# A change to a kernel

A Trainium2 kernel in raw Bass for eight cores. Each change is traced through the code before it is run; then its result is given, and at the end why.

## The inputs

From the reference program:

~~~python
kernel_name = 'mk_seq_postln_d1_jaxref_1024_1702a1'
def setup_inputs(seed: int = 0):
    np.random.seed(seed)
    _w = jnp.asarray
    def _L0_attn_setup():
        import jax, jax.numpy as jnp
        import numpy as np
        NUM_HEADS = 16
        key = jax.random.key(seed)
        ks = jax.random.split(key, 5)
        B, L, D = (2, 2048, 1024)
        x = jax.random.normal(ks[0], (B, L, D), dtype=jnp.float32)
        s = 1.0 / np.sqrt(D)
        Wqkv_w = jax.random.normal(ks[1], (3 * D, D), dtype=jnp.float32) * s
        Wqkv_b = jax.random.normal(ks[2], (3 * D,), dtype=jnp.float32) * 0.01
        out_w = jax.random.normal(ks[3], (D, D), dtype=jnp.float32) * s
        out_b = jax.random.normal(ks[4], (D,), dtype=jnp.float32) * 0.01
        return {'x': x, 'Wqkv_w': Wqkv_w, 'Wqkv_b': Wqkv_b, 'out_w': out_w, 'out_b': out_b}
    _L0_attn_in = _L0_attn_setup()
    def _L0_ffn_setup():
        import jax, jax.numpy as jnp
        import numpy as np
        DIM = 1024
        HIDDEN = 3072
        SCALE = 1.0 / 127.0
        def _dequant(w_int, dtype):
            return w_int.astype(dtype) * jnp.asarray(SCALE, dtype)
        key = jax.random.key(seed)
        k_x, k_g, k_u, k_d = jax.random.split(key, 4)
        x = jax.random.normal(k_x, (4, 2048, DIM), dtype=jnp.float32)
        w_gate = jax.random.randint(k_g, (HIDDEN, DIM), -127, 128, dtype=jnp.int32)
        w_up = jax.random.randint(k_u, (HIDDEN, DIM), -127, 128, dtype=jnp.int32)
        w_down = jax.random.randint(k_d, (DIM, HIDDEN), -127, 128, dtype=jnp.int32)
        return {'x': x, 'w_gate': w_gate, 'w_up': w_up, 'w_down': w_down}
    _L0_ffn_in = _L0_ffn_setup()
    _d = {
        "L0_attn_x": _L0_attn_in["x"],
        "L0_attn_Wqkv_w": _L0_attn_in["Wqkv_w"],
        "L0_attn_Wqkv_b": _L0_attn_in["Wqkv_b"],
        "L0_attn_out_w": _L0_attn_in["out_w"],
        "L0_attn_out_b": _L0_attn_in["out_b"],
        "L0_ffn_w_gate": _L0_ffn_in["w_gate"],
        "L0_ffn_w_up": _L0_ffn_in["w_up"],
        "L0_ffn_w_down": _L0_ffn_in["w_down"],
    }
    _x0 = _d["L0_attn_x"]
    _d["L0_attn_x"] = jax.random.normal(jax.random.fold_in(jax.random.key(seed), 1), (16, 2048, 1024), dtype=_x0.dtype)
    del _x0
    return _d
~~~

## The kernel

This version passes the check below.

~~~python
import contextlib
import numpy as np
import concourse.bass as bass
import concourse.mybir as mybir
from concourse.bass_utils import run_bass_kernel_spmd
F32 = mybir.dt.float32
BF16 = mybir.dt.bfloat16
I32 = mybir.dt.int32
AF = mybir.ActivationFunctionType
ALU = mybir.AluOpType
P = 128
D = 1024
DC = D // P
H3 = 3072
H3C = H3 // P
HEADS = 16
L = 2048
SEQS = 2
CHUNKS = SEQS * L // P
TILES = CHUNKS // 4
SCALE_K = 0.125
SQ = 1.0 / 127.0
EPS = 1e-5
SC, YO, ST, TR = 2, 4, 6, 7
SEMAPHORES = (
    "const", "cols", "vb", "ob", "wo0", "wo1", "xf0", "xf1", "xr0", "xr1", "tm0", "tm1", "fm0", "fm1",
    "wqk0", "wqk1", "wqk2", "wqk3", "wqk4", "wqk5", "wqk6", "wqk7", "wv0", "wv1",
    "cv2", "cv3", "cv4", "cv5", "cvd",
    "pair0", "pair1", "pair2", "pair3", "pair4", "pair5",
    "wd0", "wd1", "wd2", "wd3", "wd4", "wd5", "wd6",
    "lf0", "lf1", "lt0", "lt1", "lt2", "lt3", "out0", "out1", "out2",
    "proj", "kev", "qev", "vev", "kscale", "sc", "mask", "y", "yev", "S", "Sev", "kT", "ktev",
    "op", "xob", "res", "sq", "mean", "var", "sqrt", "rstd", "ln", "x1T", "x1ev",
    "g", "u", "silu", "h", "dn",
)
def at_slot(h):
    return 8 * (h // 8) + 4 * (h % 2) + (h % 8) // 2
def s_evacs(G):
    return G - G // 16
def gu_bank(f, hc):
    if f == 0 and hc < 12:
        return 0
    return 4 * (f % 2) + 2 * (hc % 2)
def dn_bank(f, cc):
    side = f % 2 if cc >= 2 else 1 - f % 2
    return 4 * side + 2 * (cc % 2)
WD_LOADS = [(0, 4), (4, 8), (8, 12), (12, 16), (16, 19), (19, 21), (21, 24)]
WD_OF = [i for i, (a, b) in enumerate(WD_LOADS) for _ in range(a, b)]
def build_core_program():
    nc = bass.Bass("TRN2", target_bir_lowering=False, dynamic_dma_scratch_size=8192)
    x_h = nc.dram_tensor("x", [SEQS * L, D], F32, kind="ExternalInput").ap()
    xT_h = nc.dram_tensor("xT", [TILES, P, DC, 512], F32, kind="ExternalInput").ap()
    wqk_h = nc.dram_tensor("wqk", [8, P, DC * 256], F32, kind="ExternalInput").ap()
    wv_h = nc.dram_tensor("wv", [2, P, DC * 512], F32, kind="ExternalInput").ap()
    cols_h = nc.dram_tensor("cols", [P, 16], F32, kind="ExternalInput").ap()
    vb_h = nc.dram_tensor("vb", [1, D], F32, kind="ExternalInput").ap()
    wo_h = nc.dram_tensor("wo", [2, P, DC * 512], F32, kind="ExternalInput").ap()
    ob_h = nc.dram_tensor("ob", [1, D], F32, kind="ExternalInput").ap()
    wgu_h = nc.dram_tensor("wgu", [6, P, 8192], I32, kind="ExternalInput").ap()
    wd_h = nc.dram_tensor("wd", [P, H3C * D], I32, kind="ExternalInput").ap()
    out_h = nc.dram_tensor("out", [SEQS * L, D], F32, kind="ExternalOutput").ap()
    wgu_scr = nc.dram_tensor("wgu_scr", [4, P, 8192], BF16, kind="Internal").ap()
    wd_scr = nc.dram_tensor("wd_scr", [P, H3C * D], BF16, kind="Internal").ap()
    x1t_scr = nc.dram_tensor("x1t_scr", [CHUNKS, P, D], BF16, kind="Internal").ap()
    x1f_scr = nc.dram_tensor("x1f_scr", [CHUNKS, P, D], BF16, kind="Internal").ap()
    probe = nc.alloc_sbuf_tensor("_base_probe", [P, 4], F32)
    top = [nc.lookup_mloc(probe).addr]
    def put(name, shape, dtype, offset):
        return nc.alloc_sbuf_tensor_at(name, shape, dtype, offset=offset)
    def at(name, shape, dtype):
        o = (top[0] + 63) // 64 * 64
        n = 1
        for s in shape[1:]:
            n *= s
        top[0] = o + n * mybir.dt.size(dtype)
        return put(name, shape, dtype, o), o
    wqk, base = at("wqk_bf", [P, 8, DC, 256], BF16)
    wv, _ = at("wv_bf", [P, 2, DC, 512], BF16)
    pairs = [None, None]
    pairs += [put("wgu%d" % j, [P, 2, DC, 512], BF16, base + 16384 * (j - 2)) for j in (2, 3, 4)]
    pairs[0], _ = at("wgu0", [P, 2, DC, 512], BF16)
    pairs[1], _ = at("wgu1", [P, 2, DC, 512], BF16)
    wo, base = at("wo_bf", [P, 2, DC, 512], BF16)
    pairs.append(put("wgu5", [P, 2, DC, 512], BF16, base))
    qk0, h_base = at("qk0", [P, 16, 512], BF16)
    v0, _ = at("v0", [P, 4, D], BF16)
    h_fm = put("h_fm", [P, H3C, 512], BF16, h_base)
    v1, wd_base = at("v1", [P, 4, D], BF16)
    qk1, _ = at("qk1", [P, 16, 512], BF16)
    at_sb, _ = at("at_sb", [P, 2, HEADS, P], BF16)
    k_tm, _ = at("k_tm", [P, 2, D], BF16)
    y_fm, _ = at("y_fm", [P, DC, P], BF16)
    x1f, _ = at("x1f", [P, 2, D], BF16)
    S_sb, _ = at("S_sb", [P, 512], BF16)
    vb_bc, _ = at("vb_bc", [P, D], BF16)
    ob_bc, _ = at("ob_bc", [P, D], BF16)
    top[0] = wd_base + H3C * D * 2
    wd = put("wd_bf", [P, H3C, D], BF16, wd_base)
    qk, v = (qk0, qk1), (v0, v1)
    x_fm, base = at("x_fm", [P, 2, DC, 512], BF16)
    x1_fm = put("x1_fm", [P, 2, 4, DC, P], BF16, base)
    h1f, _ = at("h1f", [P, 3, D], F32)
    xr, base = at("xr", [P, 2, D], F32)
    x1_in = put("x1_in", [P, 4, D], BF16, base)
    x1_tm, _ = at("x1_tm", [P, 2, D], BF16)
    silu_s, _ = at("silu_s", [P, 2, 512], BF16)
    sqs, _ = at("sqs", [P, D], BF16)
    ident, _ = at("ident", [P, P], BF16)
    mask, _ = at("mask", [P, P], BF16)
    cols, _ = at("cols_sb", [P, 16], F32)
    ones, _ = at("ones", [1, P], BF16)
    zeros, _ = at("zeros", [1, 512], BF16)
    eps, _ = at("eps", [P, 1], F32)
    stats, _ = at("stats", [P, 3, 8], F32)
    assert top[0] <= 229376, top[0]
    ps = nc.alloc_psum_tensor("ps", [P, 8, 512], F32)
    tr = ps[:, TR, :].bitcast(BF16)
    mask8 = mask[:].unsqueeze(1).to_broadcast([P, 8, P])
    def two(b):
        return ps[:, b:b + 2, :].rearrange("p a n -> p (a n)")
    with contextlib.ExitStack() as ctx:
        sem = {n: ctx.enter_context(nc.semaphore(n)) for n in SEMAPHORES}
        block = ctx.enter_context(nc.Block())
        @block.tensor
        def _(e):
            def projection(T, idx):
                b = idx % 2
                if idx == 0:
                    e.wait_ge(sem["xf%d" % (T % 2)], 16 * (T // 2 + 1))
                if T > 0 and idx < 2:
                    e.wait_ge(sem["vev"], 8 * T - 1 + idx)
                if idx < 16:
                    i = idx // 2
                    oc = i if b else 8 + i
                    if idx >= 2:
                        e.wait_ge(sem["qev" if b else "kev"], 8 * T + i)
                    if T == 0 and i % 2 == 0:
                        e.wait_ge(sem["wqk%d" % (oc // 2)], 16)
                    for kc in range(DC):
                        ins = e.matmul(ps[:, b, :], wqk[:, oc // 2, kc, (oc % 2) * P:(oc % 2 + 1) * P],
                                       x_fm[:, T % 2, kc, :], start=(kc == 0), stop=(kc == DC - 1))
                else:
                    s, n2 = (idx - 16) // 2, idx % 2
                    if idx < 18:
                        e.wait_ge(sem["qev" if b else "kev"], 8 * T + 8)
                        if T == 0:
                            e.wait_ge(sem["wv%d" % n2], 16)
                    else:
                        e.wait_ge(sem["vev"], 8 * T + idx - 17)
                    for kc in range(DC):
                        ins = e.matmul(ps[:, b, :], x_fm[:, T % 2, kc, s * P:(s + 1) * P],
                                       wv[:, n2, kc, :], start=(kc == 0), stop=(kc == DC - 1))
                ins.then_inc(sem["proj"], 1)
            def gate(f, hc):
                n = 24 * f + hc
                b = gu_bank(f, hc)
                if hc == 0:
                    e.wait_ge(sem["lf%d" % (f % 2)], 16 * (f // 2 + 1))
                if f == 0 and hc % 4 == 0:
                    e.wait_ge(sem["pair%d" % (hc // 4)], 16)
                if f == 0 and hc == 0:
                    e.wait_ge(sem["vev"], 8 * TILES - 1)
                elif f == 0 and hc <= 12:
                    e.wait_ge(sem["silu"], hc)
                elif f == 0 and hc == 13:
                    e.wait_ge(sem["mask"], 2 * CHUNKS)
                elif hc < 2:
                    e.wait_ge(sem["res"], CHUNKS + 4 * (f - 1) + hc + 1)
                else:
                    e.wait_ge(sem["silu"], n - 1)
                for kc in range(DC):
                    ins = e.matmul(ps[:, b, :], pairs[hc // 4][:, 0, kc, (hc % 4) * P:(hc % 4 + 1) * P],
                                   x1_fm[:, f % 2, :, kc, :], start=(kc == 0), stop=(kc == DC - 1))
                ins.then_inc(sem["g"], 1)
            def up(f, hc):
                n = 24 * f + hc
                b = gu_bank(f, hc) + 1
                if f == 0 and hc == 0:
                    e.wait_ge(sem["vev"], 8 * TILES)
                elif f == 0 and hc <= 12:
                    e.wait_ge(sem["h"], hc)
                elif hc >= 2 and not (f == 0 and hc == 13):
                    e.wait_ge(sem["h"], n - 1)
                for kc in range(DC):
                    ins = e.matmul(ps[:, b, :], pairs[hc // 4][:, 1, kc, (hc % 4) * P:(hc % 4 + 1) * P],
                                   x1_fm[:, f % 2, :, kc, :], start=(kc == 0), stop=(kc == DC - 1))
                ins.then_inc(sem["u"], 1)
            def fill(G, k):
                T, idx = G // 4, 6 * (G % 4) + k
                if T < TILES - 1:
                    projection(T + 1, idx)
                elif idx % 2 == 0:
                    gate(0, idx // 2)
                else:
                    up(0, idx // 2)
            def scores(G, half):
                T, c = G // 4, G % 4
                if c == 0 and half == 0:
                    e.wait_ge(sem["kev"], 8 * T + 8)
                    e.wait_ge(sem["qev"], 8 * T + 8)
                if 2 * G + half > 0:
                    e.wait_ge(sem["mask"], 2 * G + half)
                for h in range(8 * half, 8 * half + 8):
                    r0, q = 64 * (h % 2), (h % 8) // 2
                    ins = e.matmul(ps[:, SC + h % 2, q * P:(q + 1) * P],
                                   qk[T % 2][r0:r0 + 64, 8 + h // 2, c * P:(c + 1) * P],
                                   qk[T % 2][r0:r0 + 64, h // 2, c * P:(c + 1) * P],
                                   start=(q == 0), stop=(q == 3), skip_group_check=True)
                ins.then_inc(sem["sc"], 1)
            def attend(G):
                T, c, g = G // 4, G % 4, G % 16
                e.wait_ge(sem["mask"], 2 * G + 2)
                e.wait_ge(sem["vev"], 8 * T + 2 * c + 2)
                if G > 0:
                    e.wait_ge(sem["res"], G)
                for h in range(HEADS):
                    r0, pair = 64 * (h % 2), h // 2
                    ins = e.matmul(ps[r0:r0 + 64, YO + pair // 4, (pair % 4) * P:(pair % 4 + 1) * P],
                                   v[T % 2][:, c, h * 64:(h + 1) * 64], at_sb[:, G % 2, at_slot(h), :],
                                   start=(pair % 4 == 0), stop=(g == 0), skip_group_check=True)
                if g > 0:
                    e.wait_ge(sem["Sev"], s_evacs(G))
                    for h in range(HEADS):
                        r0, pair = 64 * (h % 2), h // 2
                        ins = e.matmul(ps[r0:r0 + 64, YO + pair // 4, (pair % 4) * P:(pair % 4 + 1) * P],
                                       S_sb[r0:r0 + 64, pair * 64:(pair + 1) * 64],
                                       qk[T % 2][r0:r0 + 64, pair, c * P:(c + 1) * P],
                                       start=False, stop=True, skip_group_check=True)
                ins.then_inc(sem["y"], 1)
            def update_state(G):
                T, c, g = G // 4, G % 4, G % 16
                if g == 15:
                    return
                e.wait_ge(sem["ktev"], G + 1)
                if g == 0:
                    if G > 0:
                        e.wait_ge(sem["Sev"], s_evacs(G - 1))
                    e.matmul(ps[:, ST, :], ones[0:1, :], zeros[0:1, :], start=True, stop=True,
                             skip_group_check=True)
                for h in range(HEADS):
                    r0, pair = 64 * (h % 2), h // 2
                    ins = e.matmul(ps[r0:r0 + 64, ST, pair * 64:(pair + 1) * 64],
                                   k_tm[:, G % 2, h * 64:(h + 1) * 64], v[T % 2][:, c, h * 64:(h + 1) * 64],
                                   start=False, stop=(g == 14), skip_group_check=True)
                ins.then_inc(sem["S"], 1)
            def out_projection(G):
                e.wait_ge(sem["yev"], G + 1)
                for n2 in range(2):
                    if G == 0:
                        e.wait_ge(sem["wo%d" % n2], 16)
                    for kc in range(DC):
                        ins = e.matmul(ps[:, YO + n2, :], y_fm[:, kc, :], wo[:, n2, kc, :],
                                       start=(kc == 0), stop=(kc == DC - 1))
                ins.then_inc(sem["op"], 1)
            def k_transposes(G):
                T, c = G // 4, G % 4
                if c == 0:
                    e.wait_ge(sem["kev"], 8 * T + 8)
                if G > 2:
                    e.wait_ge(sem["x1ev"], G - 2)
                for fc in range(DC):
                    ins = e.transpose(tr[:, fc * P:(fc + 1) * P], qk[T % 2][:, 8 + fc, c * P:(c + 1) * P], ident[:])
                ins.then_inc(sem["kT"], 1)
            def x1_transposes(G):
                e.wait_ge(sem["ln"], G + 1)
                e.wait_ge(sem["ktev"], min(G + 3, CHUNKS))
                if G > 0:
                    e.wait_ge(sem["x1ev"], G)
                for fc in range(DC):
                    ins = e.transpose(tr[:, fc * P:(fc + 1) * P], x1_tm[:, G % 2, fc * P:(fc + 1) * P], ident[:])
                ins.then_inc(sem["x1T"], 1)
            def down(f, cc):
                b = dn_bank(f, cc)
                n = CHUNKS + 4 * f + cc
                if cc >= 2:
                    e.wait_ge(sem["h"], 24 * f + 21 + cc)
                elif f > 0:
                    e.wait_ge(sem["res"], n - 1)
                elif cc == 0:
                    e.wait_ge(sem["res"], CHUNKS)
                else:
                    e.wait_ge(sem["x1ev"], CHUNKS)
                    e.wait_ge(sem["Sev"], s_evacs(CHUNKS - 1))
                for hc in range(H3C):
                    if cc == 0:
                        e.wait_ge(sem["h"], 24 * f + hc + 1)
                        if f == 0:
                            e.wait_ge(sem["wd%d" % WD_OF[hc]], 16)
                    for n2 in range(2):
                        ins = e.matmul(ps[:, b + n2, :], h_fm[:, hc, cc * P:(cc + 1) * P],
                                       wd[:, hc, n2 * 512:(n2 + 1) * 512],
                                       start=(hc == 0), stop=(hc == H3C - 1))
                ins.then_inc(sem["dn"], 1)
            e.wait_ge(sem["const"], 7)
            for idx in range(24):
                projection(0, idx)
                if idx == 18:
                    scores(0, 0)
                if idx == 20:
                    scores(0, 1)
                if idx == 22:
                    k_transposes(0)
            for G in range(CHUNKS):
                more = G + 1 < CHUNKS
                if more:
                    scores(G + 1, 0)
                fill(G, 0)
                attend(G)
                update_state(G)
                fill(G, 1)
                if more:
                    scores(G + 1, 1)
                fill(G, 2)
                if more:
                    k_transposes(G + 1)
                fill(G, 3)
                out_projection(G)
                fill(G, 4)
                if G > 0:
                    x1_transposes(G - 1)
                fill(G, 5)
            for hc in range(12, H3C):
                gate(0, hc)
                up(0, hc)
                if hc == 13:
                    x1_transposes(CHUNKS - 1)
            for f in range(TILES):
                for hc in range(H3C if f else 0):
                    gate(f, hc)
                    up(f, hc)
                for cc in range(4):
                    down(f, cc)
        @block.vector
        def _(e):
            def q_evacuation(T, i):
                e.wait_ge(sem["proj"], 24 * T + 2 * i + 2)
                e.tensor_scalar(qk[T % 2][:, i, :], ps[:, 1, :], 1.0, cols[:, i:i + 1],
                                ALU.mult, ALU.add).then_inc(sem["qev"], 1)
            def v_evacuation(T, j):
                e.wait_ge(sem["proj"], 24 * T + 16 + j + 1)
                s, n2 = j // 2, j % 2
                e.tensor_tensor(v[T % 2][:, s, n2 * 512:(n2 + 1) * 512], ps[:, n2, :],
                                vb_bc[:, n2 * 512:(n2 + 1) * 512], ALU.add).then_inc(sem["vev"], 1)
            def hidden(f, hc):
                n = 24 * f + hc
                e.wait_ge(sem["silu"], n + 1)
                e.wait_ge(sem["u"], n + 1)
                e.tensor_tensor(h_fm[:, hc, :], silu_s[:, n % 2, :], ps[:, gu_bank(f, hc) + 1, :],
                                ALU.mult).then_inc(sem["h"], 1)
            def fill(G, k):
                T, idx = G // 4, 6 * (G % 4) + k
                if T == TILES - 1:
                    if idx % 2:
                        hidden(0, idx // 2)
                elif idx >= 16:
                    v_evacuation(T + 1, idx - 16)
                elif idx % 2:
                    q_evacuation(T + 1, idx // 2)
            def causal(G, half):
                e.wait_ge(sem["sc"], 2 * G + half + 1)
                e.tensor_tensor(at_sb[:, G % 2, 8 * half:8 * half + 8, :],
                                ps[:, SC:SC + 2, :].rearrange("p a (b q) -> p (a b) q", q=P),
                                mask8, ALU.mult).then_inc(sem["mask"], 1)
            def residual(G):
                e.wait_ge(sem["op"], G + 1)
                e.wait_ge(sem["xob"], G + 1)
                if G > 2:
                    e.wait_ge(sem["ln"], G - 2)
                e.scalar_tensor_tensor(h1f[:, G % 3, :], two(YO), 1.0, xr[:, G % 2, :], ALU.mult, ALU.add,
                                       accum_out=stats[:, G % 3, 0:1]).then_inc(sem["res"], 1)
            def residual2(f, cc):
                n = CHUNKS + 4 * f + cc
                q = 4 * f + cc
                e.wait_ge(sem["dn"], q + 1)
                e.wait_ge(sem["lt%d" % cc], 16 * (f + 1))
                if q > 2:
                    e.wait_ge(sem["out%d" % (n % 3)], 16 * (q // 3))
                else:
                    e.wait_ge(sem["ln"], n - 2)
                e.scalar_tensor_tensor(h1f[:, n % 3, :], two(dn_bank(f, cc)), SQ * SQ, x1_in[:, cc, :],
                                       ALU.mult, ALU.add,
                                       accum_out=stats[:, n % 3, 0:1]).then_inc(sem["res"], 1)
            def moments(n):
                st = stats[:, n % 3, :]
                e.wait_ge(sem["res"], n + 1)
                e.tensor_scalar_mul(st[:, 2:3], st[:, 0:1], -1.0 / (D * D)).then_inc(sem["mean"], 1)
                e.tensor_scalar_mul(st[:, 3:4], st[:, 0:1], -1.0 / D).then_inc(sem["mean"], 1)
                e.wait_ge(sem["mean"], 2 * n + 2)
                e.wait_ge(sem["sq"], n + 1)
                e.scalar_tensor_tensor(st[:, 4:5], st[:, 0:1], st[:, 2:3], st[:, 1:2],
                                       ALU.mult, ALU.add).then_inc(sem["var"], 1)
            def reciprocal(n):
                e.wait_ge(sem["sqrt"], n + 1)
                e.reciprocal(stats[:, n % 3, 6:7], stats[:, n % 3, 5:6]).then_inc(sem["rstd"], 1)
            def x1_evacuation(G):
                e.wait_ge(sem["x1T"], G + 1)
                if G > 1:
                    e.wait_ge(sem["fm%d" % (G % 2)], 16 * (G // 2))
                e.tensor_copy(x1f[:, G % 2, :], tr).then_inc(sem["x1ev"], 1)
            e.wait_ge(sem["cols"], 16)
            e.tensor_scalar_mul(cols[:, 8:16], cols[:, 8:16], SCALE_K).then_inc(sem["kscale"], 1)
            e.wait_ge(sem["const"], 7)
            for idx in range(24):
                if idx == 16:
                    e.wait_ge(sem["vb"], 16)
                if idx >= 16:
                    v_evacuation(0, idx - 16)
                elif idx % 2:
                    q_evacuation(0, idx // 2)
                if idx == 18:
                    causal(0, 0)
                if idx == 20:
                    causal(0, 1)
            for G in range(CHUNKS):
                more = G + 1 < CHUNKS
                if more:
                    causal(G + 1, 0)
                fill(G, 0)
                fill(G, 1)
                if more:
                    causal(G + 1, 1)
                fill(G, 2)
                fill(G, 3)
                residual(G)
                fill(G, 4)
                moments(G)
                if G > 0:
                    x1_evacuation(G - 1)
                reciprocal(G)
                fill(G, 5)
            for f in range(TILES):
                for hc in range(0 if f else 12, H3C):
                    hidden(f, hc)
                    if f == 0 and hc == 13:
                        x1_evacuation(CHUNKS - 1)
                    if f > 0 and hc == 1:
                        reciprocal(CHUNKS + 4 * f - 1)
                for cc in range(4):
                    residual2(f, cc)
                    moments(CHUNKS + 4 * f + cc)
                    if cc < 3 or f == TILES - 1:
                        reciprocal(CHUNKS + 4 * f + cc)
        @block.scalar
        def _(e):
            def k_evacuation(T, i):
                e.wait_ge(sem["proj"], 24 * T + 2 * i + 1)
                e.activation(qk[T % 2][:, 8 + i, :], ps[:, 0, :], AF.Identity, bias=cols[:, 8 + i:9 + i],
                             scale=SCALE_K).then_inc(sem["kev"], 1)
            def silu(f, hc):
                n = 24 * f + hc
                e.wait_ge(sem["g"], n + 1)
                if n > 1:
                    e.wait_ge(sem["h"], n - 1)
                e.activation(silu_s[:, n % 2, :], ps[:, gu_bank(f, hc), :], AF.Silu,
                             scale=SQ).then_inc(sem["silu"], 1)
            def fill(G, k):
                T, idx = G // 4, 6 * (G % 4) + k
                if idx % 2 == 0:
                    if T == TILES - 1:
                        silu(0, idx // 2)
                    elif idx < 16:
                        k_evacuation(T + 1, idx // 2)
            def square(n):
                e.wait_ge(sem["res"], n + 1)
                e.activation(sqs[:], h1f[:, n % 3, :], AF.Square, scale=1.0 / 32.0,
                             accum_out=stats[:, n % 3, 1:2]).then_inc(sem["sq"], 1)
            def root(n):
                e.wait_ge(sem["var"], n + 1)
                e.activation(stats[:, n % 3, 5:6], stats[:, n % 3, 4:5], AF.Sqrt,
                             bias=eps[:]).then_inc(sem["sqrt"], 1)
            def k_tokens(G):
                e.wait_ge(sem["kT"], G + 1)
                e.activation(k_tm[:, G % 2, :], tr, AF.Copy).then_inc(sem["ktev"], 1)
            e.wait_ge(sem["kscale"], 1)
            e.wait_ge(sem["const"], 7)
            for idx in range(0, 16, 2):
                k_evacuation(0, idx // 2)
            k_tokens(0)
            for G in range(CHUNKS):
                fill(G, 0)
                e.wait_ge(sem["y"], G + 1)
                e.activation(y_fm[:].rearrange("p a n -> p (a n)"), two(YO), AF.Copy).then_inc(sem["yev"], 1)
                if (G + 1) % 16 > 0:
                    e.wait_ge(sem["S"], s_evacs(G + 1))
                    e.activation(S_sb[:], ps[:, ST, :], AF.Copy).then_inc(sem["Sev"], 1)
                fill(G, 2)
                if G + 1 < CHUNKS:
                    k_tokens(G + 1)
                fill(G, 4)
                square(G)
                root(G)
            for f in range(TILES):
                for hc in range(0 if f else 12, H3C):
                    silu(f, hc)
                    if f > 0 and hc == 1:
                        root(CHUNKS + 4 * f - 1)
                for cc in range(4):
                    square(CHUNKS + 4 * f + cc)
                    if cc < 3 or f == TILES - 1:
                        root(CHUNKS + 4 * f + cc)
        @block.gpsimd
        def _(e):
            def load_x_fm(T):
                if T > 1:
                    e.wait_ge(sem["proj"], 24 * (T - 1))
                e.dma_start(out=x_fm[:, T % 2, :, :], in_=xT_h[T],
                            max_dma_last_dim=8192).then_inc(sem["xf%d" % (T % 2)], 16)
            def convert(k):
                if k < 16:
                    c = slice((k % 4) * 2048, (k % 4 + 1) * 2048)
                    e.dma_start(out=wgu_scr[k // 4][:, c], in_=wgu_h[2 + k // 4][:, c],
                                max_dma_last_dim=8192).then_inc(sem["cv%d" % (2 + k // 4)], 16)
                elif k < 28:
                    c = slice((k - 16) * 2048, (k - 15) * 2048)
                    e.dma_start(out=wd_scr[:, c], in_=wd_h[:, c],
                                max_dma_last_dim=8192).then_inc(sem["cvd"], 16)
            def add_bias(G):
                e.wait_ge(sem["xr%d" % (G % 2)], 16 * (G // 2 + 1))
                e.tensor_tensor(xr[:, G % 2, :], xr[:, G % 2, :], ob_bc[:], ALU.add).then_inc(sem["xob"], 1)
            def normalise(n, dest):
                st = stats[:, n % 3, :]
                e.wait_ge(sem["rstd"], n + 1)
                e.tensor_scalar(dest, h1f[:, n % 3, :], st[:, 3:4], st[:, 6:7],
                                ALU.add, ALU.mult).then_inc(sem["ln"], 1)
            def load_wqk(i):
                e.dma_start(out=wqk[:, i, :, :], in_=wqk_h[i],
                            max_dma_last_dim=8192).then_inc(sem["wqk%d" % i], 16)
            load_x_fm(0)
            load_wqk(4)
            load_wqk(0)
            load_wqk(5)
            e.memset(ident[:], 0.0).then_inc(sem["const"], 1)
            e.wait_ge(sem["const"], 1)
            e.affine_select(out=ident[:], in_=ident[:], compare_op=ALU.not_equal, fill=1.0, base=0,
                            pattern=[[-1, P]], channel_multiplier=1).then_inc(sem["const"], 1)
            e.memset(mask[:], 1.0).then_inc(sem["const"], 1)
            e.wait_ge(sem["const"], 3)
            e.affine_select(out=mask[:], in_=mask[:], compare_op=ALU.is_ge, fill=0.0, base=0,
                            pattern=[[1, P]], channel_multiplier=-1).then_inc(sem["const"], 1)
            e.memset(ones[:], 1.0).then_inc(sem["const"], 1)
            e.memset(zeros[:], 0.0).then_inc(sem["const"], 1)
            e.memset(eps[:], EPS).then_inc(sem["const"], 1)
            for i in (1, 6, 2, 7, 3):
                load_wqk(i)
            e.dma_start(out=vb_bc[:], in_=vb_h.partition_broadcast(P)).then_inc(sem["vb"], 16)
            for n2 in range(2):
                e.dma_start(out=wv[:, n2, :, :], in_=wv_h[n2],
                            max_dma_last_dim=8192).then_inc(sem["wv%d" % n2], 16)
            load_x_fm(1)
            e.dma_start(out=ob_bc[:], in_=ob_h.partition_broadcast(P)).then_inc(sem["ob"], 16)
            for n2 in range(2):
                e.dma_start(out=wo[:, n2, :, :], in_=wo_h[n2],
                            max_dma_last_dim=8192).then_inc(sem["wo%d" % n2], 16)
            e.wait_ge(sem["ob"], 16)
            add_bias(0)
            for G in range(CHUNKS):
                T = G // 4
                if G + 1 < CHUNKS:
                    add_bias(G + 1)
                if G % 4 == 0 and T + 2 < TILES:
                    load_x_fm(T + 2)
                if G in (1, 2):
                    e.dma_start(out=pairs[G - 1][:].rearrange("p a b c -> p (a b c)"), in_=wgu_h[G - 1],
                                max_dma_last_dim=8192).then_inc(sem["pair%d" % (G - 1)], 16)
                if G >= 3:
                    convert(2 * (G - 3))
                    convert(2 * (G - 3) + 1)
                if G > 1:
                    e.wait_ge(sem["tm%d" % (G % 2)], 16 * (G // 2))
                    e.wait_ge(sem["x1T"], G - 1)
                normalise(G, x1_tm[:, G % 2, :])
            for n in range(CHUNKS, 2 * CHUNKS):
                normalise(n, h1f[:, n % 3, :])
        @block.sync
        def _(e):
            def load_xr(G):
                if G > 1:
                    e.wait_ge(sem["res"], G - 1)
                e.dma_start(out=xr[:, G % 2, :], in_=x_h[G * P:(G + 1) * P, :]).then_inc(sem["xr%d" % (G % 2)], 16)
            def store_x1(G):
                e.wait_ge(sem["ln"], G + 1)
                e.dma_start(out=x1t_scr[G], in_=x1_tm[:, G % 2, :]).then_inc(sem["tm%d" % (G % 2)], 16)
            def store_x1f(G):
                e.wait_ge(sem["x1ev"], G + 1)
                e.dma_start(out=x1f_scr[G], in_=x1f[:, G % 2, :]).then_inc(sem["fm%d" % (G % 2)], 16)
            def load_x1f(f):
                e.wait_ge(sem["fm0"], 16 * (2 * f + 2))
                e.wait_ge(sem["fm1"], 16 * (2 * f + 2))
                if f < 2:
                    e.wait_ge(sem["proj"], 24 * (TILES - 1 + f))
                else:
                    e.wait_ge(sem["u"], 24 * (f - 1))
                e.dma_start(out=x1_fm[:, f % 2, :, :, :].rearrange("p s k t -> p s (k t)"),
                            in_=x1f_scr[4 * f:4 * f + 4].rearrange("s p n -> p s n"),
                            ).then_inc(sem["lf%d" % (f % 2)], 16)
            def load_x1(f, cc):
                n = CHUNKS + 4 * f + cc
                e.wait_ge(sem["tm%d" % (cc % 2)], 16 * (2 * f + cc // 2 + 1))
                if f > 0:
                    e.wait_ge(sem["res"], n - 3)
                e.dma_start(out=x1_in[:, cc, :], in_=x1t_scr[4 * f + cc]).then_inc(sem["lt%d" % cc], 16)
            def load_pair(j):
                e.wait_ge(sem["cv%d" % j], 64)
                e.dma_start(out=pairs[j][:].rearrange("p a b c -> p (a b c)"),
                            in_=wgu_scr[j - 2]).then_inc(sem["pair%d" % j], 16)
            def load_wd(i):
                a, b = WD_LOADS[i]
                e.dma_start(out=wd[:, a:b, :].rearrange("p a n -> p (a n)"),
                            in_=wd_scr[:, a * D:b * D]).then_inc(sem["wd%d" % i], 16)
            def store_out(q):
                n = CHUNKS + q
                e.wait_ge(sem["ln"], n + 1)
                e.dma_start(out=out_h[q * P:(q + 1) * P, :], in_=h1f[:, n % 3, :]).then_inc(sem["out%d" % (n % 3)], 16)
            e.dma_start(out=cols[:], in_=cols_h).then_inc(sem["cols"], 16)
            e.wait_ge(sem["wv1"], 16)
            load_xr(0)
            load_xr(1)
            for G in range(CHUNKS):
                if G == CHUNKS - 6:
                    load_x1f(0)
                if G == CHUNKS - 4:
                    e.wait_ge(sem["proj"], 24 * TILES)
                    load_pair(2)
                    load_pair(3)
                    load_pair(4)
                    load_x1f(1)
                if G + 2 < CHUNKS:
                    load_xr(G + 2)
                store_x1(G)
                if G > 0:
                    store_x1f(G - 1)
            e.wait_ge(sem["op"], CHUNKS)
            e.wait_ge(sem["xob"], CHUNKS)
            load_pair(5)
            e.wait_ge(sem["cvd"], 16 * 12)
            for i in (6, 0, 1, 2, 3, 4):
                load_wd(i)
            e.wait_ge(sem["res"], CHUNKS)
            for cc in range(4):
                load_x1(0, cc)
            store_x1f(CHUNKS - 1)
            e.wait_ge(sem["fm0"], 16 * CHUNKS // 2)
            e.wait_ge(sem["fm1"], 16 * CHUNKS // 2)
            load_wd(5)
            for f in range(TILES):
                if f > 0 and f + 1 < TILES:
                    load_x1f(f + 1)
                for cc in range(4):
                    if f + 1 < TILES:
                        load_x1(f + 1, cc)
                    store_out(4 * f + cc)
            e.wait_ge(sem["out0"], 16 * 11)
            e.wait_ge(sem["out1"], 16 * 10)
            e.wait_ge(sem["out2"], 16 * 11)
    return nc
_NC_CACHE = {}
def kernel(L0_attn_x, L0_attn_Wqkv_w, L0_attn_Wqkv_b, L0_attn_out_w,
           L0_attn_out_b, L0_ffn_w_gate, L0_ffn_w_up, L0_ffn_w_down):
    x = np.ascontiguousarray(np.asarray(L0_attn_x, dtype=np.float32))
    wqkv = np.asarray(L0_attn_Wqkv_w, np.float32)
    bias = np.asarray(L0_attn_Wqkv_b, np.float32)
    wqk = np.ascontiguousarray(wqkv[:2 * D].reshape(8, 256, DC, P).transpose(0, 3, 2, 1)).reshape(8, P, DC * 256)
    wv = np.ascontiguousarray(wqkv[2 * D:].reshape(2, 512, DC, P).transpose(0, 3, 2, 1)).reshape(2, P, DC * 512)
    cols = np.ascontiguousarray(bias[:2 * D].reshape(16, P).T)
    vb = np.ascontiguousarray(bias[2 * D:].reshape(1, D))
    wo = np.ascontiguousarray(np.asarray(L0_attn_out_w, np.float32).reshape(2, 512, DC, P)
                              .transpose(0, 3, 2, 1)).reshape(2, P, DC * 512)
    ob = np.ascontiguousarray(np.asarray(L0_attn_out_b, np.float32).reshape(1, D))
    gu = np.stack([np.asarray(L0_ffn_w_gate, np.int32), np.asarray(L0_ffn_w_up, np.int32)])
    wgu = np.ascontiguousarray(gu.reshape(2, 6, 512, DC, P).transpose(1, 4, 0, 3, 2)).reshape(6, P, 8192)
    wd = np.ascontiguousarray(np.asarray(L0_ffn_w_down, np.int32).reshape(D, H3C, P)
                              .transpose(2, 1, 0)).reshape(P, H3C * D)
    if "nc" not in _NC_CACHE:
        _NC_CACHE["nc"] = build_core_program()
    nc = _NC_CACHE["nc"]
    in_maps = []
    for core in range(8):
        xc = x[2 * core:2 * core + 2].reshape(SEQS * L, D)
        xT = np.ascontiguousarray(xc.reshape(TILES, 512, DC, P).transpose(0, 3, 2, 1))
        in_maps.append({
            "x": np.ascontiguousarray(xc), "xT": xT, "wqk": wqk, "wv": wv, "cols": cols, "vb": vb,
            "wo": wo, "ob": ob, "wgu": wgu, "wd": wd,
        })
    res = run_bass_kernel_spmd(nc, in_maps, core_ids=list(range(8)))
    return np.concatenate([r["out"].reshape(SEQS, L, D) for r in res.results], axis=0)
~~~

## The check

Each version is built for the chip and then run in the instruction-level simulator with its race detector on. The run must end, and the outputs must be finite and agree with the reference within bounds. A version can fail by a data race, a semaphore race, a deadlock, NaN or inf, wrong values, a read of memory that it has not written, or a refusal by the build. The simulator fills memory that was never written with NaN and refuses most reads of bytes that still belong to an earlier tile. The race detector takes semaphore waits and drains, with what follows from them, as order. Queue order serves between TensorE's matmuls and transposes, except in the row-tile case below; on another engine it does not order a compute instruction's write after an earlier compute instruction's read, whatever the distance. It also counts as data races, when nothing orders them, two engines on one PSUM bank and 32-partition quadrant, reads included; two matmuls from different row tiles of one tiling mode into one bank and quadrant; and two Pool instructions in which different Q7 cores both read or both write the same 16 partitions, the cores being counted from each operand's start partition. A wait on an engine's compute instruction covers its earlier compute instructions. Most reads of SBUF or PSUM bytes last written under another tensor's name are refused, padding included.

## Change 1, to the kernel above

~~~diff
--- before.py
+++ after.py
@@ -23,20 +23,22 @@
 EPS = 1e-5
 SC, YO, ST, TR = 2, 4, 6, 7
 SEMAPHORES = (
-    "const", "cols", "vb", "ob", "wo0", "wo1", "xf0", "xf1", "xr0", "xr1", "tm0", "tm1", "fm0", "fm1",
+    "const", "cols", "vb", "ob", "wo0", "wo1", "xf0", "xf1", "xr0", "xr1", "ks", "kt", "tm0", "tm1", "fm0", "fm1",
     "wqk0", "wqk1", "wqk2", "wqk3", "wqk4", "wqk5", "wqk6", "wqk7", "wv0", "wv1",
     "cv2", "cv3", "cv4", "cv5", "cvd",
     "pair0", "pair1", "pair2", "pair3", "pair4", "pair5",
     "wd0", "wd1", "wd2", "wd3", "wd4", "wd5", "wd6",
     "lf0", "lf1", "lt0", "lt1", "lt2", "lt3", "out0", "out1", "out2",
-    "proj", "kev", "qev", "vev", "kscale", "sc", "mask", "y", "yev", "S", "Sev", "kT", "ktev",
-    "op", "xob", "res", "sq", "mean", "var", "sqrt", "rstd", "ln", "x1T", "x1ev",
+    "proj", "kev", "qev", "vev", "kscale", "sc", "mask", "y", "yev", "S", "Sev", "kT", "ktev", "kz",
+    "op", "xob", "res", "sq", "mean", "var", "sqrt", "rstd", "ln", "x1y",
     "g", "u", "silu", "h", "dn",
 )
 def at_slot(h):
     return 8 * (h // 8) + 4 * (h % 2) + (h % 8) // 2
 def s_evacs(G):
     return G - G // 16
+def k_turned(t):
+    return t - 1 - (t + 1) // 16
 def gu_bank(f, hc):
     if f == 0 and hc < 12:
         return 0
@@ -47,7 +49,7 @@
 WD_LOADS = [(0, 4), (4, 8), (8, 12), (12, 16), (16, 19), (19, 21), (21, 24)]
 WD_OF = [i for i, (a, b) in enumerate(WD_LOADS) for _ in range(a, b)]
 def build_core_program():
-    nc = bass.Bass("TRN2", target_bir_lowering=False, dynamic_dma_scratch_size=8192)
+    nc = bass.Bass("TRN2", target_bir_lowering=False, dynamic_dma_scratch_size=4096)
     x_h = nc.dram_tensor("x", [SEQS * L, D], F32, kind="ExternalInput").ap()
     xT_h = nc.dram_tensor("xT", [TILES, P, DC, 512], F32, kind="ExternalInput").ap()
     wqk_h = nc.dram_tensor("wqk", [8, P, DC * 256], F32, kind="ExternalInput").ap()
@@ -62,7 +64,8 @@
     wgu_scr = nc.dram_tensor("wgu_scr", [4, P, 8192], BF16, kind="Internal").ap()
     wd_scr = nc.dram_tensor("wd_scr", [P, H3C * D], BF16, kind="Internal").ap()
     x1t_scr = nc.dram_tensor("x1t_scr", [CHUNKS, P, D], BF16, kind="Internal").ap()
-    x1f_scr = nc.dram_tensor("x1f_scr", [CHUNKS, P, D], BF16, kind="Internal").ap()
+    x1y_scr = nc.dram_tensor("x1y_scr", [CHUNKS * 4, 32, 4, 256], BF16, kind="Internal").ap()
+    kz_scr = nc.dram_tensor("kz_scr", [2, 4, 32, 4, 256], BF16, kind="Internal").ap()
     probe = nc.alloc_sbuf_tensor("_base_probe", [P, 4], F32)
     top = [nc.lookup_mloc(probe).addr]
     def put(name, shape, dtype, offset):
@@ -90,7 +93,7 @@
     at_sb, _ = at("at_sb", [P, 2, HEADS, P], BF16)
     k_tm, _ = at("k_tm", [P, 2, D], BF16)
     y_fm, _ = at("y_fm", [P, DC, P], BF16)
-    x1f, _ = at("x1f", [P, 2, D], BF16)
+    x1y, _ = at("x1y", [P, 2, D], BF16)
     S_sb, _ = at("S_sb", [P, 512], BF16)
     vb_bc, _ = at("vb_bc", [P, D], BF16)
     ob_bc, _ = at("ob_bc", [P, D], BF16)
@@ -98,11 +101,13 @@
     wd = put("wd_bf", [P, H3C, D], BF16, wd_base)
     qk, v = (qk0, qk1), (v0, v1)
     x_fm, base = at("x_fm", [P, 2, DC, 512], BF16)
-    x1_fm = put("x1_fm", [P, 2, 4, DC, P], BF16, base)
+    x1_fm = put("x1_fm", [P, 2, 16, DC, 32], BF16, base)
     h1f, _ = at("h1f", [P, 3, D], F32)
     xr, base = at("xr", [P, 2, D], F32)
     x1_in = put("x1_in", [P, 4, D], BF16, base)
     x1_tm, _ = at("x1_tm", [P, 2, D], BF16)
+    kl, _ = at("kl", [P, 4, 256], BF16)
+    kz, _ = at("kz", [P, D], BF16)
     silu_s, _ = at("silu_s", [P, 2, 512], BF16)
     sqs, _ = at("sqs", [P, D], BF16)
     ident, _ = at("ident", [P, P], BF16)
@@ -155,7 +160,7 @@
                 n = 24 * f + hc
                 b = gu_bank(f, hc)
                 if hc == 0:
-                    e.wait_ge(sem["lf%d" % (f % 2)], 16 * (f // 2 + 1))
+                    e.wait_ge(sem["lf%d" % (f % 2)], 64 * (f // 2 + 1))
                 if f == 0 and hc % 4 == 0:
                     e.wait_ge(sem["pair%d" % (hc // 4)], 16)
                 if f == 0 and hc == 0:
@@ -231,7 +236,7 @@
                 T, c, g = G // 4, G % 4, G % 16
                 if g == 15:
                     return
-                e.wait_ge(sem["ktev"], G + 1)
+                e.wait_ge(sem["ktev"], G + 1 - G // 16)
                 if g == 0:
                     if G > 0:
                         e.wait_ge(sem["Sev"], s_evacs(G - 1))
@@ -253,22 +258,13 @@
                                        start=(kc == 0), stop=(kc == DC - 1))
                 ins.then_inc(sem["op"], 1)
             def k_transposes(G):
-                T, c = G // 4, G % 4
-                if c == 0:
-                    e.wait_ge(sem["kev"], 8 * T + 8)
-                if G > 2:
-                    e.wait_ge(sem["x1ev"], G - 2)
+                if G == 0:
+                    e.wait_ge(sem["kev"], 8)
+                else:
+                    e.wait_ge(sem["ktev"], G)
                 for fc in range(DC):
-                    ins = e.transpose(tr[:, fc * P:(fc + 1) * P], qk[T % 2][:, 8 + fc, c * P:(c + 1) * P], ident[:])
+                    ins = e.transpose(tr[:, fc * P:(fc + 1) * P], qk[0][:, 8 + fc, G * P:(G + 1) * P], ident[:])
                 ins.then_inc(sem["kT"], 1)
-            def x1_transposes(G):
-                e.wait_ge(sem["ln"], G + 1)
-                e.wait_ge(sem["ktev"], min(G + 3, CHUNKS))
-                if G > 0:
-                    e.wait_ge(sem["x1ev"], G)
-                for fc in range(DC):
-                    ins = e.transpose(tr[:, fc * P:(fc + 1) * P], x1_tm[:, G % 2, fc * P:(fc + 1) * P], ident[:])
-                ins.then_inc(sem["x1T"], 1)
             def down(f, cc):
                 b = dn_bank(f, cc)
                 n = CHUNKS + 4 * f + cc
@@ -279,7 +275,6 @@
                 elif cc == 0:
                     e.wait_ge(sem["res"], CHUNKS)
                 else:
-                    e.wait_ge(sem["x1ev"], CHUNKS)
                     e.wait_ge(sem["Sev"], s_evacs(CHUNKS - 1))
                 for hc in range(H3C):
                     if cc == 0:
@@ -311,19 +306,15 @@
                 if more:
                     scores(G + 1, 1)
                 fill(G, 2)
-                if more:
-                    k_transposes(G + 1)
+                if G == 0:
+                    k_transposes(1)
                 fill(G, 3)
                 out_projection(G)
                 fill(G, 4)
-                if G > 0:
-                    x1_transposes(G - 1)
                 fill(G, 5)
             for hc in range(12, H3C):
                 gate(0, hc)
                 up(0, hc)
-                if hc == 13:
-                    x1_transposes(CHUNKS - 1)
             for f in range(TILES):
                 for hc in range(H3C if f else 0):
                     gate(f, hc)
@@ -392,11 +383,20 @@
             def reciprocal(n):
                 e.wait_ge(sem["sqrt"], n + 1)
                 e.reciprocal(stats[:, n % 3, 6:7], stats[:, n % 3, 5:6]).then_inc(sem["rstd"], 1)
-            def x1_evacuation(G):
-                e.wait_ge(sem["x1T"], G + 1)
+            def turn_x1(G):
+                e.wait_ge(sem["ln"], G + 1)
                 if G > 1:
                     e.wait_ge(sem["fm%d" % (G % 2)], 16 * (G // 2))
-                e.tensor_copy(x1f[:, G % 2, :], tr).then_inc(sem["x1ev"], 1)
+                e.transpose(x1y[:, G % 2, :], x1_tm[:, G % 2, :]).then_inc(sem["x1y"], 1)
+            def turn_k(t):
+                T, c = t // 4, t % 4
+                if c == 0:
+                    e.wait_ge(sem["kev"], 8 * T + 8)
+                if t > 2:
+                    e.wait_ge(sem["ks"], 16 * (k_turned(t) - 1))
+                e.transpose(kz[:].rearrange("p (j f b) -> p j f b", j=4, b=32),
+                            qk[T % 2][:, 8:16, c * P:(c + 1) * P].rearrange("p f (j a) -> p j f a", a=32),
+                            ).then_inc(sem["kz"], 1)
             e.wait_ge(sem["cols"], 16)
             e.tensor_scalar_mul(cols[:, 8:16], cols[:, 8:16], SCALE_K).then_inc(sem["kscale"], 1)
             e.wait_ge(sem["const"], 7)
@@ -425,14 +425,16 @@
                 fill(G, 4)
                 moments(G)
                 if G > 0:
-                    x1_evacuation(G - 1)
+                    turn_x1(G - 1)
                 reciprocal(G)
                 fill(G, 5)
+                if G + 2 < CHUNKS and G % 16 != 13:
+                    turn_k(G + 2)
             for f in range(TILES):
                 for hc in range(0 if f else 12, H3C):
                     hidden(f, hc)
                     if f == 0 and hc == 13:
-                        x1_evacuation(CHUNKS - 1)
+                        turn_x1(CHUNKS - 1)
                     if f > 0 and hc == 1:
                         reciprocal(CHUNKS + 4 * f - 1)
                 for cc in range(4):
@@ -444,6 +446,8 @@
         def _(e):
             def k_evacuation(T, i):
                 e.wait_ge(sem["proj"], 24 * T + 2 * i + 1)
+                if T > 1 and i == 0:
+                    e.wait_ge(sem["kz"], k_turned(4 * T - 5))
                 e.activation(qk[T % 2][:, 8 + i, :], ps[:, 0, :], AF.Identity, bias=cols[:, 8 + i:9 + i],
                              scale=SCALE_K).then_inc(sem["kev"], 1)
             def silu(f, hc):
@@ -469,8 +473,15 @@
                 e.activation(stats[:, n % 3, 5:6], stats[:, n % 3, 4:5], AF.Sqrt,
                              bias=eps[:]).then_inc(sem["sqrt"], 1)
             def k_tokens(G):
-                e.wait_ge(sem["kT"], G + 1)
-                e.activation(k_tm[:, G % 2, :], tr, AF.Copy).then_inc(sem["ktev"], 1)
+                if G < 2:
+                    e.wait_ge(sem["kT"], G + 1)
+                    e.activation(k_tm[:, G, :], tr, AF.Copy).then_inc(sem["ktev"], 1)
+                else:
+                    e.wait_ge(sem["kt"], 64 * k_turned(G))
+                    e.wait_ge(sem["S"], s_evacs(G - 1))
+                    e.activation(k_tm[:, G % 2, :].rearrange("p (f i b) -> p f i b", i=4, b=32),
+                                 kl[:].rearrange("p i (f b) -> p f i b", b=32),
+                                 AF.Copy).then_inc(sem["ktev"], 1)
             e.wait_ge(sem["kscale"], 1)
             e.wait_ge(sem["const"], 7)
             for idx in range(0, 16, 2):
@@ -484,9 +495,11 @@
                     e.wait_ge(sem["S"], s_evacs(G + 1))
                     e.activation(S_sb[:], ps[:, ST, :], AF.Copy).then_inc(sem["Sev"], 1)
                 fill(G, 2)
-                if G + 1 < CHUNKS:
+                if G == 0:
+                    k_tokens(1)
+                fill(G, 4)
+                if 0 < G < CHUNKS - 1 and G % 16 != 14:
                     k_tokens(G + 1)
-                fill(G, 4)
                 square(G)
                 root(G)
             for f in range(TILES):
@@ -567,7 +580,7 @@
                     convert(2 * (G - 3) + 1)
                 if G > 1:
                     e.wait_ge(sem["tm%d" % (G % 2)], 16 * (G // 2))
-                    e.wait_ge(sem["x1T"], G - 1)
+                    e.wait_ge(sem["x1y"], G - 1)
                 normalise(G, x1_tm[:, G % 2, :])
             for n in range(CHUNKS, 2 * CHUNKS):
                 normalise(n, h1f[:, n % 3, :])
@@ -580,9 +593,20 @@
             def store_x1(G):
                 e.wait_ge(sem["ln"], G + 1)
                 e.dma_start(out=x1t_scr[G], in_=x1_tm[:, G % 2, :]).then_inc(sem["tm%d" % (G % 2)], 16)
-            def store_x1f(G):
-                e.wait_ge(sem["x1ev"], G + 1)
-                e.dma_start(out=x1f_scr[G], in_=x1f[:, G % 2, :]).then_inc(sem["fm%d" % (G % 2)], 16)
+            def store_k(t):
+                e.wait_ge(sem["kz"], k_turned(t))
+                e.dma_start(out=kz_scr[t % 2].rearrange("i a j n -> (i a) (j n)"), in_=kz[:]).then_inc(sem["ks"], 16)
+            def load_k(t):
+                e.wait_ge(sem["ks"], 16 * k_turned(t))
+                if t > 2:
+                    e.wait_ge(sem["ktev"], 1 + k_turned(t))
+                for j in range(4):
+                    e.dma_start(out=kl[32 * j:32 * j + 32, :, :],
+                                in_=kz_scr[t % 2, :, :, j, :].rearrange("i a n -> a i n")).then_inc(sem["kt"], 16)
+            def store_x1y(G):
+                e.wait_ge(sem["x1y"], G + 1)
+                e.dma_start(out=x1y_scr[4 * G:4 * G + 4].rearrange("i b j n -> (i b) (j n)"),
+                            in_=x1y[:, G % 2, :]).then_inc(sem["fm%d" % (G % 2)], 16)
             def load_x1f(f):
                 e.wait_ge(sem["fm0"], 16 * (2 * f + 2))
                 e.wait_ge(sem["fm1"], 16 * (2 * f + 2))
@@ -590,9 +614,10 @@
                     e.wait_ge(sem["proj"], 24 * (TILES - 1 + f))
                 else:
                     e.wait_ge(sem["u"], 24 * (f - 1))
-                e.dma_start(out=x1_fm[:, f % 2, :, :, :].rearrange("p s k t -> p s (k t)"),
-                            in_=x1f_scr[4 * f:4 * f + 4].rearrange("s p n -> p s n"),
-                            ).then_inc(sem["lf%d" % (f % 2)], 16)
+                for j in range(4):
+                    e.dma_start(out=x1_fm[32 * j:32 * j + 32, f % 2, :, :, :].rearrange("p c k a -> p c (k a)"),
+                                in_=x1y_scr[16 * f:16 * f + 16, :, j, :].rearrange("c b n -> b c n"),
+                                ).then_inc(sem["lf%d" % (f % 2)], 16)
             def load_x1(f, cc):
                 n = CHUNKS + 4 * f + cc
                 e.wait_ge(sem["tm%d" % (cc % 2)], 16 * (2 * f + cc // 2 + 1))
@@ -616,6 +641,9 @@
             load_xr(0)
             load_xr(1)
             for G in range(CHUNKS):
+                if 0 < G < CHUNKS - 1 and G % 16 != 14:
+                    store_k(G + 1)
+                    load_k(G + 1)
                 if G == CHUNKS - 6:
                     load_x1f(0)
                 if G == CHUNKS - 4:
@@ -628,7 +656,7 @@
                     load_xr(G + 2)
                 store_x1(G)
                 if G > 0:
-                    store_x1f(G - 1)
+                    store_x1y(G - 1)
             e.wait_ge(sem["op"], CHUNKS)
             e.wait_ge(sem["xob"], CHUNKS)
             load_pair(5)
@@ -638,7 +666,7 @@
             e.wait_ge(sem["res"], CHUNKS)
             for cc in range(4):
                 load_x1(0, cc)
-            store_x1f(CHUNKS - 1)
+            store_x1y(CHUNKS - 1)
             e.wait_ge(sem["fm0"], 16 * CHUNKS // 2)
             e.wait_ge(sem["fm1"], 16 * CHUNKS // 2)
             load_wd(5)
@@ -667,7 +695,7 @@
                               .transpose(0, 3, 2, 1)).reshape(2, P, DC * 512)
     ob = np.ascontiguousarray(np.asarray(L0_attn_out_b, np.float32).reshape(1, D))
     gu = np.stack([np.asarray(L0_ffn_w_gate, np.int32), np.asarray(L0_ffn_w_up, np.int32)])
-    wgu = np.ascontiguousarray(gu.reshape(2, 6, 512, DC, P).transpose(1, 4, 0, 3, 2)).reshape(6, P, 8192)
+    wgu = np.ascontiguousarray(gu.reshape(2, 6, 512, 4, DC, 32).transpose(1, 3, 5, 0, 4, 2)).reshape(6, P, 8192)
     wd = np.ascontiguousarray(np.asarray(L0_ffn_w_down, np.int32).reshape(D, H3C, P)
                               .transpose(2, 1, 0)).reshape(P, H3C * D)
     if "nc" not in _NC_CACHE:
~~~

### Trace

1. Hunks in order.
- Semaphores: adds `ks`, `kt`, `kz`; `x1T` and `x1ev` give way to `x1y`. Adds `k_turned`.
- Scratch argument 8192 to 4096; DRAM `x1f_scr` becomes `x1y_scr`, and `kz_scr` is new.
- SBUF: `x1f` becomes `x1y`, `x1_fm` is reshaped to `[P, 2, 16, DC, 32]`, `kl` and `kz` are new.
- PE: `lf` wait to 64, the `ktev` count in `update_state`, `k_transposes` for chunks 0 and 1 only, `x1_transposes` and the `x1ev` wait in `down` removed.
- DVE: `turn_x1`, `turn_k`. ACT: `kz` wait in `k_evacuation`, two-way `k_tokens`, moved after `fill(G, 4)`.
- Pool: `x1T` wait becomes `x1y`. SP: `store_k`, `load_k`, `store_x1y`, four-part `load_x1f`.
- Host: `wgu` row order.

2. Space. Through `v0`: 32768+16384+32768+16384+16384+8192 = 122880. `wd` brings 172032, `x_fm` 188416, `h1f` 200704, `xr` 208896, `x1_tm` 212992, `kl` and `kz` 217088, `silu_s` and `sqs` 221184, the small tiles about 223200. A 4096 scratch gives about 227400, under 229376. The 4096 added equals the 4096 taken from scratch. Pool DMAs are unchanged and use long runs (few descriptors per engine); the Trainium skill does not say how small this argument may be.

3. Does the DVE transpose give the layout the gate expects? The skill's VectorE page says the DVE transposes independent 32×32 blocks. So `x1y[32i+b, 32c+a]` = x1[token 32i+a, feature 32c+b], with c = 8j+k. `store_x1y` writes rows `(i b)` and columns `(j n)`, n = 32k+a. `load_x1f` puts it at `x1_fm[32j+b, f%2, c, k, a]`, c now the 32-token block. The matmul reads `[:, f%2, :, kc, :]`: 16×32 = 512 tokens, feature 256j+32kc+b on partition 32j+b. The host's `reshape(2, 6, 512, 4, DC, 32).transpose(1, 3, 5, 0, 4, 2)` gives partition (j, b), then gate/up, k, 512 columns. They match.

4. K layout. The input view `p j f a` holds feature f·128+32i+b on partition 32i+b, token 32j+a. Blocks (j, f) go to `kz[32i+a, j, f, b]`. `load_k` places `kl[32j+a, i, 32f+b]`. `k_tokens` reads `p f i b` into column 128f+32i+b, the right feature of token 32j+a. Is the operand legal? Both are bf16 SBUF, 128 partitions, three free dims with equal shapes, innermost 32; the skill's SBUF page describes an operand as partitions from dim 0 plus steps within the partition, which this obeys. The four part loads cover all partitions and bytes of `kl`.

5. Counts. `turn_k(t)` runs for t = 2..30 without 15. `k_turned`: 2→1, 14→13, 16→14, 30→28. SP's condition (`G % 16 != 14`, t = G+1) and ACT's give the same set. `ktev`: chunks 0 and 1 give 2, chunk 14 gives 15, chunk 16 gives 16, chunk 30 gives 30. `update_state` asks G+1-G//16: 15, 16 and 30 there. They agree.

6. Buffer reuse. `kz`: `turn_k(t)` waits `ks` at 16·(k_turned-1), the previous store done. `kl`: `load_k(t)` waits `ktev` 1+k_turned(t); for t=3 that is 3, `k_tokens(2)` done; for t=16 it is 15, `k_tokens(14)` done. `k_tm`: `k_tokens(G)` waits `S` at s_evacs(G-1), which covers `update_state(G-2)`; at G=16, 15 covers chunk 14.

7. `kz_scr[t % 2]` across the gap: can `store_k(16)` overwrite slot 0 while `load_k(14)` reads? There is no `load_k(15)` to impose a wait. `store_k(16)` waits `kz` 14; `turn_k(16)` has c=0 and waits `kev` 40. ACT issues `k_evacuation(4, 7)` in G=14, after `k_tokens(14)` in G=13 waited `kt` 64·13. So load 14 landed first. For ordinary t, `load_k(t-1)` waited for `k_tokens(t-2)`. Closed.

8. `qk` reuse. `k_evacuation(T, 0)` waits `kz` k_turned(4T-5): T=2 gives 2 (t=3), T=5 gives 13. The reads of k by `turn_k` for t=2 and 3 have no `kev` wait, but DVE already passed `sc` from `scores(0, 0)`, which waited `kev` 8. `h_fm` lies over `qk0`: does `hidden(0, 8)` on DVE write over bytes that DVE's own `turn_k(27)` read, with only queue order? The chain is kz → `store_k(27)` → `kt` → `k_tokens(27)` → `ktev` → `update_state(27)` → later `up` → `u`, which `hidden` awaits. Ordered.

9. The `wd` overlay. Offsets: `qk1` is hc 4–11, `k_tm` 16–17, `x1y` 19–20. SP waited `kz` 28 in `store_k(30)` before `load_wd(1)`. `k_tm` is last read by `update_state(30)`, before `op` 32. `x1y` is hit only by `load_wd(5)`, after both `fm` waits reach 256.

10. Removed waits. Bank 7 now holds only the transposes of chunks 0 and 1; `k_transposes(1)` waits `ktev` 1, and `update_state(1)` waits `ktev` 2 before any later use. `down(0, 1)` on banks 6–7 keeps its `Sev` wait, for the state bank. `x1_tm[G%2]`: `normalise(G)` waits `x1y` G-1, that is `turn_x1(G-2)`, and the `tm` store. `x1y` itself waits `fm`. No `x1T` or `x1ev` reference remains.

11. Shared completion counts. `kt` takes four DMAs, but only 64·n is awaited and the next four follow `ktev`. `lf0` likewise: `load_x1f(2)` waits `u` 24, after PE's wait for 64; f=3 waits `u` 48, after `lf1` 64. No partial count is used.

12. Deadlock. ACT at G waits `load_k(G+1)`, issued first in SP's trip G. SP's trip G-1 ends on `ln` of G-1 and `x1y` of G-2, which need ACT's `root(G-1)`, DVE trip G-1 and Pool trip G-1, all earlier. `turn_k(G+1)` at the end of DVE trip G-1 needs `store_k(G)`, first in SP trip G-1, and at a tile start the `kev` of ACT trip G-1 in `fill(·, 2)`. In trip 1: `load_k(2)` needs `ln` 1 and `kz` 1, from trip 0. At SP G=28, `load_k(29)` precedes the `proj` 192 wait. At the end `turn_x1(31)` follows `ln` 32 and `fm1` 240, while `wd5` is needed only by `down`. No cycle.

13. Weighing. No fault is found. The riskiest accesses are the four-dimensional DVE transpose, whose builder checks are not printed, and the `kz_scr` reuse across skipped chunk 15, closed by `e.wait_ge(sem["kev"], 8 * T + 8)` in `turn_k`. The smaller scratch is a lesser doubt. The forecast is a pass.

Verdict before the run: it passes the check (chance of passing: 81 in 100).

### Result

The version passed the check. It also gave the right result on a Trainium2 chip.

## Why change 1 passed

A near version failed with a data race:

~~~text
RaceCondition: Single-core race (core 0)
WRITE(vb_bc_64) without proper synchronization with prior op WRITE(x_fm_67) that updates xf0 to 16, but this WRITE only waited on xf0 >= 0. Both are SDMA packets (numbered per (queue, engine) ring, over the whole run, in the order their producers registered them): prior is packets on SWDGE queue 0 (qPoolDynamic) engines 0,1,2,3,4,5,6,7,8,9,10,11,12,13,14,15 (#0 on engine 0); current is packets on SWDGE queue 0 (qPoolDynamic) engines 0,1,2,3,4,5,6,7,8,9,10,11,12,13,14,15 (#9 on engine 0): same ring (engine 0), but no packet from #0 up to (not including) #9 carries DMB or WB, and a bit on the la [cut]
[cut]
~~~

From that version to this one (the hunks that bear on the fault; 6 others are left out):

~~~diff
--- before.py
+++ after.py
@@ -95,6 +93,4 @@
     at_sb, _ = at("at_sb", [P, 2, HEADS, P], BF16)
     k_tm, _ = at("k_tm", [P, 2, D], BF16)
-    kl, _ = at("kl", [P, 2, 4, 256], BF16)
-    kz, _ = at("kz", [P, 2, D], BF16)
     y_fm, _ = at("y_fm", [P, DC, P], BF16)
     x1y, _ = at("x1y", [P, 2, D], BF16)
@@ -111,4 +107,6 @@
     x1_in = put("x1_in", [P, 4, D], BF16, base)
     x1_tm, _ = at("x1_tm", [P, 2, D], BF16)
+    kl, _ = at("kl", [P, 4, 256], BF16)
+    kz, _ = at("kz", [P, D], BF16)
     silu_s, _ = at("silu_s", [P, 2, 512], BF16)
     sqs, _ = at("sqs", [P, D], BF16)
~~~

The place most likely to break is the space under `wd`. The tiles from `v1` to `ob_bc` share its bytes, then `top[0] = wd_base + H3C * D * 2` puts `x_fm` 49152 bytes past `wd_base`. No assert compares the shared tiles with that figure. Here they add up to 8192+16384+8192+4096+2048+4096+1024+2048+2048 = 48128, so `ob_bc` ends 1024 bytes short of `x_fm`.

The near version declared `kl` and `kz`, double-buffered, between `k_tm` and `y_fm`: 4096 bytes each. The sum became 56320, and `vb_bc` lay at 52224 to 54272, that is 3072 to 5120 into `x_fm`, inside slot 0 (8192 bytes). The message names exactly that pair: the write of `vb_bc` against the `x_fm` write that raises `xf0` to 16. Both ran on the Pool queue with no wait on `xf0` between (the waits on `const` that stand there do not cover the load), and the skill's DMA page says descriptors there are pipelined, so a queue does not order their writes.

This version declares `kl` and `kz` after `x1_tm`, past the reset, at 2048 bytes each. The 4096 bytes now count in `top[0]` and are met by the smaller `dynamic_dma_scratch_size`. The deciding fact is the code's arithmetic; the message confirms the pair. That `S_sb`, `ob_bc` and the end of `x1y` also lay in `x_fm` there follows from the sums; the part of the message shown does not name them.

The trace in hindsight. The forecast was right. Steps 2 and 9 came nearest to the real risk: step 2 put `kl` and `kz` after `x1_tm`, and step 9 placed `qk1`, `k_tm` and `x1y` inside `wd`, but neither added the shared tiles to 48128 against 49152.

Step 10 is false in "Bank 7 now holds only the transposes of chunks 0 and 1": `down(0, 1)` uses banks 6 and 7, and `up(1, 1)` uses `gu_bank(1, 1) + 1` = 7. Both follow the transposes, so its finding stands.

The result settles the doubts on the transpose's operand and the 4096 scratch. Step 2 rested on a guess about descriptor counts, step 13 on unprinted builder checks.

To carry over. When a tile is added to a region that later shares its bytes with one large tile and the offset is then reset, add the region's tiles against the large tile's size; the final `assert top[0] <= 229376` does not see an overrun there.
